# A change to a kernel

A Trainium2 kernel in raw Bass. Each change is traced through the code before it is run; then its result is given, and at the end why.

## The inputs

From the reference program:

~~~python
kernel_name = 'mk_gnn_preln_d2_gnn_r32_9a9099'
~~~

The reference program's inputs, by name, type and shape:

~~~text
x: float32 [50000, 128]
src: int32 [100000]
dst: int32 [100000]
edge_attr_64: float32 [1650000, 64]
L0_gnn_Wl1: float32 [128, 128]
L0_gnn_bl1: float32 [128]
L0_gnn_Wr1: float32 [128, 128]
L0_gnn_Wlh: float32 [2, 128, 128]
L0_gnn_blh: float32 [2, 128]
L0_gnn_Wrh: float32 [2, 128, 128]
L1_gnn_W: float32 [128, 128]
L1_gnn_att_src: float32 [128]
L1_gnn_att_dst: float32 [128]
L1_gnn_bias: float32 [128]
L1_gnn_We: float32 [64, 128]
L1_gnn_be: float32 [128]
~~~

## The kernel

This version passes the check below. Parts that the changes do not touch are left out, as marked.

~~~python
import concourse.bass as bass
from concourse import mybir
from contextlib import ExitStack
F32 = mybir.dt.float32
BF16 = mybir.dt.bfloat16
I32 = mybir.dt.int32
ALU = mybir.AluOpType
ACT = mybir.ActivationFunctionType
AX = mybir.AxisListType
P = 128
N = 50000
E = 100000
D = 128
TILE = 2 * P
NG = -(-N // TILE)
NPAD = NG * TILE
TAIL = N - (NG - 1) * TILE
BEYOND = 1 << 20
NW = 3
SG = 4
NSG = NG // SG
SW = 2 * SG + 1
NWIN = NSG * SW
CH = 5
# ... lines 25 to 35 stand in the diff
NAT_P, NAT = 125, 800
CW = 132
FAR = float(1 << 18)
NOWHERE = -1000.0
BIG = 2.0 ** 126
CUT = 2.0 ** 100
LAYERS = 3
EP = (E // (RUN + 1) + 2) * (RUN + 1)
class Step:
    def __init__(self, i, off):
        if i is not None and off < 0:
            i, off = i - 1, off + UNROLL
        self.i, self.off = i, off
        self.t = off if i is None else UNROLL * i + off
# ... lines 50 to 55 stand in the diff
        own = off // SG * SW + 2 * self.k
        self.w = own if i is None else WRING * i + own
        self.win = [(own + n) % WRING for n in range(NW)]
        self.new = range(0 if self.k == 0 else 1, NW)
    def at(self, d):
        return Step(self.i, self.off + d)
    def uses(self, ring):
        return self.off // ring if self.i is None else (UNROLL // ring) * self.i + self.off // ring
def steps(eng, late, body):
    for t in range(UNROLL):
        body(Step(None, t))
    with eng.Fori(1, NG // UNROLL) as i:
        for off in range(UNROLL):
            body(Step(i, off))
    for t in range(NG // UNROLL * UNROLL, NG + late):
        body(Step(None, t))
def ahead(s, d):
    return [s.at(k) for k in range(d + 1)] if s.i is None and s.t == 0 else [s.at(d)]
def in_phase(q):
    return NG // DEEP + (q < NG % DEEP)
def gathered(q):
    return NW if q % SG == 0 else NW - 1
def columns(n):
    return (P, P + P) if n == 0 else (0, P) if n == SW - 1 else (0, TILE)
def wait(eng, sem, value):
    if not isinstance(value, int) or value > 0:
        eng.wait_ge(sem, value)
class Count:
    def __init__(self, sem):
        self.sem, self.base, self.per, self.i, self.n = sem, 0, 0, 0, 0
    def begin(self, per, i):
        self.per, self.i, self.n = per, i, 0
    def inc(self, instruction, by=1):
# ... lines 89 to 92 left out
    def at(self, n):
        return self.i * self.per + (self.base + n)
# ... lines 95 to 97 left out
def build(nc, x, src, dst, wl1, bl1, wr1, wlh, blh, wrh, w_gat, att_s, att_d, bias, out):
    ctx = ExitStack()
    with ctx:
        def sb(name, shape, dt=F32):
            return ctx.enter_context(nc.sbuf_tensor(name, shape, dt))
# ... lines 103 to 109 left out
        x1_d = nc.dram_tensor("x1_d", [NPAD, D], F32).ap()
        ident = sb("ident", [P, P])
# ... lines 112 to 115 left out
        iota_b = sb("iota_b", [P, TILE], BF16)
# ... lines 117 to 160 left out
        flag = sb("flag", [1, 1], I32)
        place = sb("place", [P, NG, CH])
        vals = sb("vals", [P, NG, CH, 4], BF16)
        cmask = sb("cmask", [P, 2, CH, TILE], BF16)
        placed = sb("placed", [P, NWIN, 4])
# ... lines 166 to 186 stand in the diff
        mv = sb("mv", [P, 2, 2, 2])
        std = sb("std", [P, 2, 2])
# ... lines 189 to 213 stand in the diff
        g_dst = sb("g_dst", [P, CW])
        g_sum = sb("g_sum", [P, CW])
# ... lines 216 to 223 left out
        w_idx = sb("w_idx", [P, 1], I32)
# ... lines 225 to 232 left out
        bank = [ctx.enter_context(nc.psum_tensor(f"bank{i}", [P, 512], F32)) for i in range(8)]
        ps_agg = [bank[0], bank[1]]
# ... lines 235 to 244 stand in the diff
                 "wt_ps wt_cp first_ps idx_g cm_done pl_ps pl_cp prep_end "
# ... lines 246 to 254 stand in the diff
        S = {n: sem(n) for n in names}
        row_ld = [sem(f"row_ld{q}") for q in range(DEEP)]
        def rows_there(eng, g, ph):
            eng.wait_ge(row_ld[g.q], 16 * gathered(g.q) * ((ph - 1) * in_phase(g.q) + g.uses(DEEP) + 1))
        block = ctx.enter_context(nc.Block())
        def tab_rows(t, p):
            return tab[p][bass.ds(t * (2 * TILE), 2 * TILE), :].rearrange("(j p r) d -> p j (r d)", j=2, r=2)
        def node_rows(a, t):
            return a[bass.ds(t * TILE, TILE), :].rearrange("(j p) d -> p j d", j=2)
        def sync_program(eng):
# ... lines 265 to 281 left out
            for to in edges:
                eng.dma_start(to[E:EP].rearrange("(p a) -> p a", p=2), pad[:, :]).then_inc(S["edge_st"], 16)
# ... lines 284 to 287 left out
            eng.wait_ge(S["flag_rdy"], 1)
# ... lines 289 to 293 left out
        def fast_sync(eng):
            def load_x(s):
# ... lines 296 to 298 left out
                else:
                    eng.dma_start(xin[:, s.r, :, :], node_rows(x, s.t)).then_inc(ld, 16)
            def store(o, ph):
                eng.wait_ge(S["g_cp"], ph * NG + o.t + 1)
                eng.wait_ge(S["u_cp"], ph * NG + o.t + 1)
                eng.dma_start(tab_rows(o.t, ph % 2), gu[:, o.r, :, :]).then_inc(S[f"st{o.r}"], 16)
            def phase0(s):
                for g in ahead(s, 2):
                    if g.there:
                        wait(eng, S["h_a"], g.t - RING + 1)
# ... lines 309 to 313 left out
            for ph in range(1, LAYERS + 1):
                ka = (ph - 1) * NG
                for r in range(RING):
                    eng.wait_ge(S[f"st{r}"], 16 * (ph * NG // RING))
                def load(g):
                    wait(eng, S["h_v"], ka + g.t - RING + 1)
                    eng.dma_start(own[:, g.r, :, :], tab_rows(g.t, (ph - 1) % 2)).then_inc(S[f"own_ld{g.r}"], 16)
                    if ph == LAYERS:
                        wait(eng, S["x1_v"], g.t - RING + 1)
                        load_x(g)
                def phase(s):
# ... lines 325 to 329 left out
                    if ph == LAYERS and s.at(-1).there:
                        o = s.at(-1)
                        eng.wait_ge(S["x1b_v"], o.t + 1)
                        eng.dma_start(node_rows(x1_d, o.t), x1b[:, o.b, :, :]).then_inc(S[f"stx{o.b}"], 16)
                    if ph == LAYERS and s.at(-5).there:
                        o = s.at(-5)
                        eng.wait_ge(S["g_cp"], ph * NG + o.t + 1)
                        eng.dma_start(node_rows(tab_c, o.t), gu[:, o.r, :, 0:CW]).then_inc(S[f"st{o.r}"], 16)
                if ph == LAYERS:
                    eng.wait_ge(S["h_a"], NG)
                    eng.wait_ge(S["one_v"], 1)
                steps(eng, 5 if ph == LAYERS else 3, phase)
            for r in range(RING):
                eng.wait_ge(S[f"st{r}"], 16 * ((LAYERS + 1) * NG // RING))
# ... lines 344 to 362 stand in the diff
            g = S["const_g"]
            eng.memset(ident[:, :], 0.0).then_inc(g, 1)
            eng.iota(iota_i[:, :], pattern=[[1, RUN]], base=0, channel_multiplier=0).then_inc(g, 1)
            eng.iota(part_i[:, :], pattern=[[P, 2]], base=0, channel_multiplier=1).then_inc(g, 1)
            eng.memset(xin[:, :, :, :], 0.0).then_inc(g, 1)
            eng.wait_ge(g, 1)
            eng.affine_select(out=ident[:, :], in_=ident[:, :], compare_op=ALU.not_equal, fill=1.0,
                              base=0, pattern=[[-1, P]], channel_multiplier=1).then_inc(g, 1)
            eng.memset(shift_m[:, :], 0.0).then_inc(S["shift_g"], 1)
            eng.wait_ge(S["shift_g"], 1)
            eng.affine_select(out=shift_m[:, :], in_=shift_m[:, :], compare_op=ALU.not_equal, fill=1.0,
                              base=1, pattern=[[-1, HALF]], channel_multiplier=1).then_inc(S["shift_g"], 1)
            eng.memset(rows[:, :, :], 0.0).then_inc(S["zrow"], 1)
# ... lines 376 to 384 left out
            eng.affine_select(out=low[:, :], in_=low[:, :], compare_op=ALU.is_ge, fill=1.0,
                              base=0, pattern=[[1, P]], channel_multiplier=-1).then_inc(S["low_g"], 1)
# ... lines 387 to 389 left out
            for q in range(2):
                eng.indirect_dma_start(out=row_d[:, q, :], out_offset=None,
                                       in_=dst.rearrange("(p a) -> p a", a=NAT),
                                       in_offset=bass.IndirectOffsetOnAxis(ap=row_i[:, q:q + 1], axis=0)
                                       ).then_inc(S["row_ld"], 16)
# ... lines 395 to 397 left out
            for q in range(2):
                for a, to in zip(view, (run_s, run_d)):
                    eng.indirect_dma_start(out=to[:, q, :], out_offset=None, in_=a,
                                           in_offset=bass.IndirectOffsetOnAxis(ap=start_i[:, q:q + 1], axis=1)
                                           ).then_inc(S["run_ld"], 16)
            eng.wait_ge(S["flag_rdy"], 1)
# ... lines 404 to 408 left out
        def fast_gpsimd(eng):
            eng.wait_ge(S["zrow"], 2)
            for ph in range(1, LAYERS + 2):
                ka = (ph - 1) * NG
                for r in range(RING):
                    eng.wait_ge(S[f"st{r}"], 16 * (ph * NG // RING))
                table = tab[(ph - 1) % 2] if ph <= LAYERS else tab_c
                width = D if ph <= LAYERS else CW
                last = 2 * NPAD - 1 if ph <= LAYERS else NPAD - 1
# ... lines 418 to 424 stand in the diff
                        wait(eng, S["pv_done"], s.t - DEEP + 2)
                    if s.i is not None:
# ... lines 427 to 433 stand in the diff
                    eng.wait_ge(S["agg_done"], LAYERS * NG)
                steps(eng, 0, gathers)
        def scalar_program(eng):
            for n in range(7):
                eng.wait_ge(S["wt_ps"], n + 1)
                to = wcat[:, n // 2, (n % 2) * D:(n % 2 + 1) * D] if n < 6 else w_t[:, :]
                eng.activation(to, bank[n][:, 0:P], ACT.Copy).then_inc(S["wt_cp"], 1)
            eng.activation(wg[:, 0:D], w_raw[:, 6, :], ACT.Copy).then_inc(S["wt_cp"], 1)
            eng.wait_ge(S["wt_ps"], 8)
            eng.activation(wg[:, D:D + 2], bank[0][:, 0:2], ACT.Copy).then_inc(S["wg_cp"], 1)
            for q in range(2):
                for k in range(4):
# ... lines 446 to 448 left out
                    to = place[:, :, :].rearrange("p (t u) c -> p t u c", u=2)[:, :, q, :] if k == 0 else \
                        vals[:, :, :, k - 1].rearrange("p (t u) c -> p t u c", u=2)[:, :, q, :]
                    eng.activation(to, view, ACT.Copy).then_inc(S["pl_cp"], 1)
            eng.wait_ge(S["flag_rdy"], 1)
# ... lines 453 to 457 left out
        def fast_scalar(eng):
            def norm_scale(g, k):
                eng.wait_ge(S["ln_v"], k + 1)
                eng.activation(std[:, g.b, :], mv[:, g.b, :, 1], ACT.Sqrt, bias=eps[:, 0:1]).then_inc(S["ln_a"], 1)
            def norm(g, k, kb, tile, at):
                eng.wait_ge(S["nmr_v"], k + 1)
                wait(eng, S["tr_done"], kb + g.t - 1)
                for j in range(2):
                    a = eng.activation(h[:, g.b, j * D:(j + 1) * D], tile[:, at, j, :], ACT.Relu,
                                       bias=nmr[:, g.b, j:j + 1], scale=rstd[:, g.b, j:j + 1])
                a.then_inc(S["h_a"], 1)
            def ht_copy(g, kb):
                eng.wait_ge(S["tr_done"], kb + g.t + 1)
                wait(eng, S["dense_done"], kb + g.t - 1)
                eng.activation(h_t[:, g.b, :], ps_t[g.b][:, 0:2 * P], ACT.Copy).then_inc(S["ht_cp"], 1)
            def g_copy(g, kb, width=D):
                eng.wait_ge(S["dense_done"], kb + g.t + 1)
                wait(eng, S[f"st{g.r}"], 16 * (kb // RING + g.uses(RING)))
                eng.activation(gu[:, g.r, :, 0:width], pair(ps_g[g.b], width, TILE), ACT.Copy).then_inc(S["g_cp"], 1)
            def phase0(s):
# ... lines 478 to 483 left out
                if s.at(-4).there:
                    g_copy(s.at(-4), 0)
# ... lines 486 to 498 stand in the diff
                kb = ph * NG
                def phase(s):
                    if ph == LAYERS and s.at(-2).there:
                        norm(s.at(-2), NG + s.t - 2, kb, x1, s.b)
                    if ph == LAYERS and s.at(-3).there:
                        ht_copy(s.at(-3), kb)
                    o = s.at(-3 if ph < LAYERS else -5)
# ... lines 506 to 512 stand in the diff
                    if ph == LAYERS and s.at(-1).there:
                        norm_scale(s.at(-1), NG + s.t - 1)
# ... lines 515 to 546 stand in the diff
            for n in range(7):
                eng.transpose(bank[n][:, 0:P], w_raw[:, n, :], ident[:, :]).then_inc(S["wt_ps"], 1)
# ... lines 549 to 551 left out
            eng.transpose(bank[7][:, 0:NAT_P], first[:, :], ident[0:NAT_P, 0:NAT_P]).then_inc(S["first_ps"], 1)
# ... lines 553 to 557 left out
            for q in range(2):
                for k in range(4):
# ... lines 560 to 563 left out
                    for c in range(CH):
                        m = eng.transpose(bank[n % 4 + 2][:, c * HALF:(c + 1) * HALF],
                                          qty[:, k, c * P:(c + 1) * P], ident[0:HALF, 0:HALF])
                    m.then_inc(S["prep_p"], 1)
            eng.wait_ge(S["flag_v"], 1)
            eng.matmul(bank[1][0:1, 0:8], ones[:, 0:1], stat[:, :], start=True, stop=True).then_inc(S["flag_ps"], 1)
            eng.wait_ge(S["flag_rdy"], 1)
# ... lines 571 to 575 left out
        def fast_tensor(eng):
            eng.wait_ge(S["pl_cp"], 8)
            def placing(s):
# ... lines 579 to 585 stand in the diff
                    for c in cs:
                        a = (w - BAND[c]) * P
                        m = eng.matmul(to[:, at:at + 3], cmask[:, s.b, c, a:a + P],
                                       vals[:, bass.ds(s.t, 1), c, 0:3].rearrange("p t v -> p (t v)"),
                                       start=(c == cs[0] and (w > 0 or s.k == 0)),
                                       stop=(c == cs[-1] and (w < NW - 1 or s.k == SG - 1)))
                m.then_inc(S["pl_ps"], 1)
            def turn_h(g, kb, ready, n):
                eng.wait_ge(ready, n)
                wait(eng, S["ht_cp"], kb + g.t - 1)
                for j in range(2):
                    m = eng.transpose(ps_t[g.b][:, j * P:(j + 1) * P], h[:, g.b, j * D:(j + 1) * D], ident[:, :])
                m.then_inc(S["tr_done"], 1)
            def dense(g, kb, w_g, w_u, width):
                eng.wait_ge(S["ht_cp"], kb + g.t + 1)
                wait(eng, S["g_cp"], kb + g.t - 1)
                if w_u is not None:
                    wait(eng, S["u_cp"], kb + g.t - 1)
# ... lines 604 to 618 left out
            for ph in range(1, LAYERS + 1):
                kb = ph * NG
                ka = (ph - 1) * NG
                def phase(s):
                    if s.there:
                        eng.wait_ge(S["mask_done"], ka + s.t + 1)
                        wait(eng, S["z_v"], ka + s.t - 1)
                        rows_there(eng, s, ph)
                        for w, j, m0 in ((0, 0, 0), (1, 0, 1), (1, 1, 2), (2, 1, 3)):
                            c0 = P * (1 - m0 % 2)
# ... lines 629 to 631 left out
                            if m0 == 1:
                                eng.wait_ge(S[f"own_ld{s.r}"], 16 * (ka // RING + s.uses(RING) + 1))
                            if m0 % 2:
                                m = eng.matmul(ps_agg[s.b][:, j * TILE:j * TILE + D], ident[:, :],
                                               own[:, s.r, j, 0:D], start=False, stop=True)
                        m.then_inc(S["agg_done"], 1)
                    if ph < LAYERS:
                        if s.at(-1).there:
                            turn_h(s.at(-1), kb, S["h_v"], ka + s.t)
# ... lines 641 to 645 left out
                        if s.at(-4).there:
                            dense(s.at(-4), kb, wg[:, :], None, D + 2)
# ... lines 648 to 689 stand in the diff
            eng.memset(ones[:, :], 1.0).then_inc(S["const_v"], 1)
            eng.memset(eps[:, :], 1e-5).then_inc(S["const_v"], 1)
# ... lines 692 to 697 left out
                eng.wait_ge(S["prep_seq"], seq[0])
            op(eng.tensor_copy(iota[:, :], iota_i[:, :]))
# ... lines 700 to 707 stand in the diff
            op(eng.tensor_scalar(even[:, :], odd_i[:, :], -1.0, 1.0, ALU.mult, ALU.add))
            op(eng.memset(zero4[:, :], 0.0))
            op(eng.memset(lead[:, :], 0.0))
            eng.wait_ge(S["zrow"], 1)
            eng.memset(rows[:, :, D:D + 1], 1.0).then_inc(S["zrow"], 1)
# ... lines 713 to 717 left out
            op(eng.tensor_reduce(stat[0:NAT_P, 0:1], cmp_n[:, :], AX.X, ALU.add))
# ... lines 719 to 731 left out
            eng.wait_ge(S["row_ld"], 32)
# ... lines 733 to 793 left out
            eng.sem_inc(S["flag_v"], 1)
            eng.wait_ge(S["flag_ps"], 1)
# ... lines 796 to 806 left out
            eng.sem_inc(S["flag_rdy"], 1)
# ... lines 808 to 813 left out
        def fast_vector(eng, op):
# ... lines 815 to 834 left out
            def scale(g, k):
# ... lines 836 to 848 left out
            def phase0(s):
                if s.there:
                    eng.wait_ge(S[f"x_ld{s.r}"], 16 * (s.uses(RING) + 1))
# ... lines 852 to 862 left out
            eng.wait_ge(S["prep_end"], NSG)
# ... lines 864 to 871 left out
            def masks(g, to, io, done, w, value):
                if w not in g.new:
                    return
                a, b = columns(2 * g.k + w)
                node = dcol[:, bass.ds(g.w + w, 1)]
                if value is None:
                    m = eng.tensor_scalar(to[:, g.win[w] % MRING, a:b], io[:, a:b], node, None, ALU.is_equal)
                else:
                    m = eng.tensor_scalar(to[:, g.win[w], a:b], io[:, a:b], node, value, ALU.not_equal, ALU.mult)
                if w == NW - 1:
                    m.then_inc(S[done], 1)
            for ph in range(1, LAYERS + 1):
                ka = (ph - 1) * NG
                kb = ph * NG
                if ph == LAYERS:
                    for r in range(RING):
                        eng.wait_ge(S[f"st{r}"], 16 * (ph * NG // RING))
                    eng.memset(gu[:, :, :, D + 2:CW], 1.0).then_inc(S["one_v"], 1)
                def phase(s):
                    def mask_part(w):
                        g = s.at(1)
                        if g.there:
                            if w == 0:
                                wait(eng, S["agg_done"], ka + g.t - 1)
# ... lines 896 to 907 left out
                    if s.there:
                        mask_part(0)
                        inv_t = inv[:, bass.ds(s.t, 1), :].rearrange("p t j -> p (t j)")
                        if ph == 1:
                            eng.wait_ge(S["cnt_v"], k + 1)
                            eng.reciprocal(inv_t, cnt[:, :]).then_inc(S["inv_v"], 1)
# ... lines 914 to 917 left out
                        wait(eng, S["h_v"], k)
# ... lines 919 to 925 left out
                    if s.there:
                        if ph < LAYERS:
                            to = h[:, s.b, :].rearrange("p (j d) -> p j d", j=2)
                            eng.wait_ge(S["tr_done"], kb + s.t - 1)
                        else:
                            to = act[:, :, :]
# ... lines 932 to 936 left out
                    if ph == LAYERS:
                        if s.there:
                            eng.wait_ge(S["h_v"], k + 1)
                            eng.wait_ge(S[f"x_ld{s.r}"], 16 * (NG // RING + s.uses(RING) + 1))
                            wait(eng, S["h_a"], NG + s.t - 1)
                            eng.tensor_tensor(x1[:, s.b, :, :], act[:, :, :], xin[:, s.r, :, :], ALU.add
                                              ).then_inc(S["x1_v"], 1)
                        o = s.at(-1)
                        if o.there:
                            scale(o, NG + o.t)
                            wait(eng, S[f"stx{o.b}"], 16 * o.uses(2))
                            eng.tensor_tensor(x1b[:, o.b, :, :], x1[:, o.b, :, :],
                                              b_bc[:, LAYERS, :].unsqueeze(1).to_broadcast([P, 2, D]), ALU.add
                                              ).then_inc(S["x1b_v"], 1)
# ... lines 951 to 1023 stand in the diff
            return rows_ if w is None else rows_[:, 0:w]
        def node_loop(eng, body):
# ... lines 1026 to 1066 left out
        def general_gpsimd(eng):
            stored = {0: 32, 1: 32, 2: 32, 3: 48}
            v_base = 0
            for ph in range(LAYERS + 1):
# ... lines 1071 to 1075 left out
                with eng.Fori(0, NE) as i:
# ... lines 1077 to 1083 left out
                    eng.sem_inc(S["turn"], 1)
                    for to, frm, c in ((g_row, table, 0), (g_sum, gen_s, 1), (g_dst, table, 1))[:k]:
                        rw.inc(eng.indirect_dma_start(out=to[:, :], out_offset=None, in_=frm,
                                                      in_offset=bass.IndirectOffsetOnAxis(ap=se[:, c:c + 1], axis=0),
                                                      bounds_check=N - 1, oob_is_err=False), 16)
                    eng.wait_ge(S["ge_v"], i * v_n + (v_base + v_n))
                    eng.sem_inc(S["turn"], 1)
# ... lines 1091 to 1095 left out
                    eng.sem_inc(S["turn"], 1)
# ... lines 1097 to 1099 left out
        def general_scalar(eng):
            v_base = m_base = 0
            for ph in range(LAYERS + 2):
                vn = NODE_V[ph]
                mn = NODE_M[ph]
                if ph == LAYERS + 1:
                    with eng.Fori(0, NE) as i:
                        eng.wait_ge(S["ge_v"], i * 18 + (8 * NE * LAYERS + 16))
                        eng.activation(g1[:, 6:7], g1[:, 5:6], ACT.Exp).then_inc(S["ge_a"], 1)
# ... lines 1109 to 1111 left out
                        eng.activation(wide[:, :], bank[2][:, 0:P], ACT.Copy).then_inc(S["ge_a"], 1)
# ... lines 1113 to 1185 left out
        def general_vector(eng):
# ... lines 1187 to 1242 left out
            for ph in range(LAYERS + 2):
# ... lines 1244 to 1251 left out
                def body(t, n):
# ... lines 1253 to 1269 left out
                    elif ph <= LAYERS:
# ... lines 1271 to 1275 left out
                        to = g_node[:, 0:D] if ph < LAYERS else wide[:, :]
# ... lines 1277 to 1324 left out
~~~

## The check

Each version is built for the chip and then run in the instruction-level simulator with its race detector on. The run must end, and the outputs must be finite and agree with the reference within bounds. A version can fail by a data race, a semaphore race, a deadlock, NaN or inf, wrong values, a read of memory that it has not written, or a refusal by the build. The simulator fills memory that was never written with NaN and refuses most reads of bytes that still belong to an earlier tile.

## Change 1, to the kernel above

~~~diff
--- before.py
+++ after.py
@@ -25,11 +25,13 @@
 RUN = CH * P
 BAND = [0, 0, 1, 1, 1]
 HALF = NG // 2
-UNROLL = 8
+UNROLL = 12
 WRING = UNROLL // SG * SW
-MRING = 6
+MRING = SW
 RING = 4
-DEEP = 8
+DEEP = 12
+GRING = UNROLL // SG
+NRING = 6
 NT = -(-N // P)
 NE = -(-E // P)
 TAIL_T = N - (NT - 1) * P
@@ -50,6 +52,8 @@
         self.b = off % 2
         self.r = off % RING
         self.q = off % DEEP
+        self.n = off % NRING
+        self.g = off // SG % GRING
         self.there = i is not None or 0 <= off < NG
         self.last = i is None and off == NG - 1
         self.k = off % SG
@@ -166,21 +170,22 @@
         idx = sb("idx", [P, NWIN], I32)
         dcol = sb("dcol", [P, NWIN])
         empty = sb("empty", [P, NWIN])
-        ibuf = sb("ibuf", [P, DEEP, NW], I32)
+        ibuf = sb("ibuf", [P, GRING, SW], I32)
         rows = sb("rows", [P, WRING, CW])
-        own = sb("own", [P, RING, 2, 2 * D])
+        sage = sb("sage", [P, 26 * D * 2])
+        own = sage[:, 0:2048].rearrange("p (r j d) -> p r j d", r=RING, j=2)
         xin = sb("xin", [P, RING, 2, D])
         mask = sb("mask", [P, MRING, TILE])
-        h = sb("h", [P, 2, 2 * D])
-        h_t = sb("h_t", [P, 2, 2 * P])
-        gu = sb("gu", [P, RING, 2, 2 * D])
+        gu = sage[:, 2048:4096].rearrange("p (r j d) -> p r j d", r=RING, j=2)
+        h = sage[:, 4096:4608].rearrange("p (b d) -> p b d", b=2)
+        h_t = sage[:, 4608:5120].rearrange("p (b d) -> p b d", b=2)
+        act = sage[:, 5120:5376].rearrange("p (j d) -> p j d", j=2)
+        zed = sage[:, 5376:5632].rearrange("p (j d) -> p j d", j=2)
+        x1 = sage[:, 5632:6144].rearrange("p (b j d) -> p b j d", b=2, j=2)
+        x1b = sage[:, 6144:6656].rearrange("p (b j d) -> p b j d", b=2, j=2)
         early = gu[0:HALF, :, :, :].rearrange("p r j d -> p (r j d)")
         w_hi = early[:, 0:RUN]
         w_d = early[:, RUN:3 * RUN].rearrange("p (q e) -> p q e", q=2)
-        act = sb("act", [P, 2, D])
-        zed = sb("zed", [P, 2, D])
-        x1 = sb("x1", [P, 2, 2, D])
-        x1b = sb("x1b", [P, 2, 2, D])
         cnt = sb("cnt", [P, 2])
         inv = sb("inv", [P, NG, 2])
         bst = sb("bst", [P, 2, 6])
@@ -189,25 +194,29 @@
         rstd = sb("rstd", [P, 2, 2])
         nmr = sb("nmr", [P, 2, 2])
         own_c = sb("own_c", [P, DEEP, 2, CW])
-        x1c = sb("x1c", [P, DEEP, 2, D])
         cut = sb("cut", [P, WRING, TILE], BF16)
-        ident_b = sb("ident_b", [P, P], BF16)
-        ident_2 = sb("ident_2", [P, P])
-        node_of = sb("node_of", [P, 2, 4 * P])
-        mx = sb("mx", [P, 2])
-        top = sb("top", [P, 2])
-        zs = sb("zs", [P, 2, 2])
-        adm = sb("adm", [P, 2, 3, 2])
-        dself = sb("dself", [P, 2, 2])
-        pself = sb("pself", [P, 2, 2])
-        own_p = sb("own_p", [P, 2, 2, D + 3])
-        ez = sb("ez", [P, NW])
-        el = sb("el", [P, NW])
-        ed = sb("ed", [P, 2, NW])
-        prob = sb("prob", [P, 2, 4 * P])
+        prob = sage[:, 0:2304].rearrange("p (w n) -> p w n", w=SW)
+        node_of = sage[:, 2304:3840].bitcast(BF16).rearrange("p (r e) -> p r e", r=NRING)
+        x1c = sage[:, 3840:5376].rearrange("p (r j d) -> p r j d", r=NRING, j=2)
+        res = sage[:, 5376:5888].rearrange("p (b j d) -> p b j d", b=2, j=2)
+        part_o = sage[:, 5888:6144].rearrange("p (j d) -> p j d", j=2)
+        score = mask
+        mx = sb("mx", [P, 2 * SG])
+        top = sb("top", [P, 2 * SG])
+        zs = sb("zs", [P, 2, 2 * SG])
+        lead_s = sb("lead_s", [P, 2 * SG])
+        adm = sb("adm", [P, 2 * SG, 2])
+        adm_r = sb("adm_r", [P, 2 * SG, 2])
+        adm_b = sb("adm_b", [P, 2 * SG, 2, 3], BF16)
+        dself = sb("dself", [P, 2 * SG])
+        pself = sb("pself", [P, 2 * SG])
+        pself_2 = sb("pself_2", [P, GRING, 2 * SG])
+        edge_v = sb("edge_v", [P, SW, 2])
+        ez = sb("ez", [P, SW])
+        el = sb("el", [P, SW])
+        ed = sb("ed", [P, GRING, SW])
         dsum = sb("dsum", [P, 2])
         rden = sb("rden", [P, 2])
-        res = sb("res", [P, 2, 2, D])
         low = sb("low", [P, P])
         se = sb("se", [P, 2], I32)
         g_row = sb("g_row", [P, CW])
@@ -235,10 +244,10 @@
         ps_t = [bank[2], bank[3]]
         ps_g = [bank[4], bank[5]]
         ps_u = [bank[6], bank[7]]
-        ps_place = [bank[0], bank[1]]
+        ps_place = [bank[0][:, 0:TILE], bank[1][:, 0:TILE], bank[0][:, TILE:2 * TILE]]
         ps_z = [bank[0], bank[1]]
-        ps_e = [bank[4], bank[5]]
-        ps_o = [bank[6], bank[7]]
+        ps_e = bank[2]
+        ps_o = bank[4:8]
         def pair(bk, w=D, stride=D):
             return bk[:, 0:2 * stride].rearrange("p (j w) -> p j w", j=2)[:, :, 0:w]
         names = ("const_g const_v prep_v prep_p prep_ld nat_ld nxt_ld wt_ld row_ld run_ld "
@@ -246,9 +255,9 @@
                  "x_ld0 x_ld1 x_ld2 x_ld3 own_ld0 own_ld1 own_ld2 own_ld3 ibuf_cp mask_done agg_done cnt_v inv_v "
                  "z_v h_v ln_v ln_a rs_v nmr_v h_a tr_done ht_cp dense_done g_cp u_cp st0 st1 st2 "
                  "st3 x1_v x1b_v stx0 stx1 "
-                 "one_v turn cl0 cl1 cl2 cl3 cl4 cl5 cl6 cl7 cut_v zm_done mx_v mt_a ad_a nm_v br_done ed_v "
-                 "ls_v pf_a os_a pr_a "
-                 "pv_done res_v cs_v es_v cd_v bn_v out0 out1 zrow ident_bv flag_v flag_ps wg_cp flag_rdy "
+                 "one_v turn cl0 cl1 cl2 cl3 cl4 cl5 cl6 cl7 cl8 cl9 cl10 cl11 cx0 cx1 cx2 cx3 cx4 cx5 cut_v sc_a zm_done "
+                 "mx_v mt_a ad_a fs_v pf_a br_done hs_v pr_a t1_v "
+                 "pv_done res_v cd_v bn_v out0 out1 zrow flag_v flag_ps wg_cp flag_rdy "
                  "ge_ld0 ge_rows0 ge_st0 ge_ld1 ge_rows1 ge_st1 ge_ld2 ge_rows2 ge_st2 ge_ld3 ge_rows3 ge_st3 "
                  "gn_ld0 gn_st0 gn_ld1 gn_st1 gn_ld2 gn_st2 gn_ld3 gn_st3 gn_ld4 gn_st4 ge_v ge_a ge_m gn_v gn_a "
                  "gn_m low_g edge_st prep_seq turn_v turn_s chain_v chain_ps shift_g").split()
@@ -344,19 +353,22 @@
             for b in range(2):
                 eng.wait_ge(S[f"stx{b}"], 16 * (NG // 2))
             def phase_c(s):
-                for g in ahead(s, 3):
+                for g in ahead(s, 4):
                     if g.there:
                         wait(eng, S["res_v"], g.t - DEEP + 1)
                         eng.dma_start(own_c[:, g.q, :, :], node_rows(tab_c, g.t)).then_inc(S[f"cl{g.q}"], 16)
-                        eng.dma_start(x1c[:, g.q, :, :], node_rows(x1_d, g.t)).then_inc(S[f"cl{g.q}"], 16)
-                o = s.at(-3)
+                g = s.at(-3)
+                if g.there:
+                    wait(eng, S["res_v"], g.t - NRING + 1)
+                    eng.dma_start(x1c[:, g.n, :, :], node_rows(x1_d, g.t)).then_inc(S[f"cx{g.n}"], 16)
+                o = s.at(-8)
                 if o.there:
                     eng.wait_ge(S["res_v"], o.t + 1)
                     if o.last:
                         eng.dma_start(out[N - TAIL:N, :], res[0:TAIL, o.b, 0, :]).then_inc(S[f"out{o.b}"], 16)
                     else:
                         eng.dma_start(node_rows(out, o.t), res[:, o.b, :, :]).then_inc(S[f"out{o.b}"], 16)
-            steps(eng, 3, phase_c)
+            steps(eng, 8, phase_c)
             for b in range(2):
                 eng.wait_ge(S[f"out{b}"], 16 * NG // 2)
         def gpsimd_program(eng):
@@ -418,7 +430,7 @@
                 def gathers(s):
                     if not s.there:
                         return
-                    eng.wait_ge(S["ibuf_cp"], ka + s.t + 1)
+                    eng.wait_ge(S["ibuf_cp"], (ph - 1) * NSG + s.uses(SG) + 1)
                     if ph <= LAYERS:
                         wait(eng, S["agg_done"], ka + s.t - DEEP + 2)
                     else:
@@ -427,7 +439,8 @@
                         eng.sem_inc(S["turn"], 1)
                     for w in s.new:
                         eng.indirect_dma_start(out=rows[:, s.win[w], 0:width], out_offset=None, in_=table,
-                                               in_offset=bass.IndirectOffsetOnAxis(ap=ibuf[:, s.q, w:w + 1], axis=0),
+                                               in_offset=bass.IndirectOffsetOnAxis(
+                                                   ap=ibuf[:, s.g, 2 * s.k + w:2 * s.k + w + 1], axis=0),
                                                bounds_check=last, oob_is_err=False
                                                ).then_inc(row_ld[s.q], 16)
                 if ph == LAYERS + 1:
@@ -486,13 +499,15 @@
                 o = s.at(-2)
                 if o.there and o.k == SG - 1:
                     eng.wait_ge(S["pl_ps"], o.t + 1)
-                    eng.activation(placed[:, bass.ds(o.w - 2 * o.k, SW), :].rearrange("p w v -> p (w v)"),
-                                   ps_place[o.off // SG % 2][:, 0:SW * 4], ACT.Copy).then_inc(S["prep_end"], 1)
+                    eng.activation(placed[:, bass.ds(o.w - 2 * o.k, SW), 0:3],
+                                   ps_place[o.g][:, 0:SW * 4].rearrange("p (w v) -> p w v", v=4)[:, :, 0:3],
+                                   ACT.Copy).then_inc(S["prep_end"], 1)
             steps(eng, 4, phase0)
             def idx_copy(g, ph):
-                wait(eng, row_ld[g.q], 16 * gathered(g.q) * ((ph - 1) * in_phase(g.q) + g.uses(DEEP)))
-                n0 = g.new[0]
-                eng.activation(ibuf[:, g.q, n0:NW], idx[:, bass.ds(g.w + n0, NW - n0)], ACT.Copy,
+                for n in range(SG):
+                    f = g.at(n)
+                    wait(eng, row_ld[f.q], 16 * gathered(f.q) * ((ph - 1) * in_phase(f.q) + f.uses(DEEP)))
+                eng.activation(ibuf[:, g.g, :], idx[:, bass.ds(g.w, SW)], ACT.Copy,
                                scale=1.0 if ph <= LAYERS else 0.5).then_inc(S["ibuf_cp"], 1)
             eng.wait_ge(S["idx_g"], 1)
             for ph in range(1, LAYERS + 1):
@@ -506,7 +521,7 @@
                     if o.there:
                         g_copy(o, kb, D if ph < LAYERS else D + 2)
                     for g in ahead(s, 4):
-                        if g.there:
+                        if g.there and g.k == 0:
                             idx_copy(g, ph)
                     if ph < LAYERS and s.at(-1).there:
                         ht_copy(s.at(-1), kb)
@@ -515,32 +530,36 @@
                 steps(eng, 5 if ph == LAYERS else 3, phase)
             def phase_c(s):
                 for g in ahead(s, 4):
-                    if g.there:
+                    if g.there and g.k == 0:
                         idx_copy(g, LAYERS + 1)
                 if s.there:
-                    eng.wait_ge(S[f"cl{s.q}"], 32 * (s.uses(DEEP) + 1))
-                    wait(eng, S["br_done"], s.t - 1)
-                    eng.activation(adm[:, s.b, 0, :], own_c[:, s.q, :, D + 1], ACT.Copy).then_inc(S["ad_a"], 1)
+                    eng.wait_ge(S["cut_v"], s.t + 1)
+                    rows_there(eng, s, LAYERS + 1)
+                    wait(eng, S["zm_done"], s.t - 2)
+                    for w in s.new:
+                        a, b = columns(2 * s.k + w)
+                        m = eng.activation(score[:, 2 * s.k + w, a:b], cut[:, s.win[w], a:b], ACT.Identity,
+                                           bias=rows[:, s.win[w], D:D + 1])
+                    m.then_inc(S["sc_a"], 1)
                 o = s.at(-1)
                 if o.there:
-                    eng.wait_ge(S["nm_v"], o.t + 1)
-                    eng.activation(pself[:, o.b, :], dself[:, o.b, :], ACT.Exp).then_inc(S["pf_a"], 1)
-                    eng.wait_ge(S["pf_a"], o.t + 1)
-                    wait(eng, S["pv_done"], o.t - 1)
-                    for j in range(2):
-                        a = eng.activation(own_p[:, o.b, j, :], own_c[:, o.q, j, 0:D + 3], ACT.Copy,
-                                           scale=pself[:, o.b, j:j + 1])
-                    a.then_inc(S["os_a"], 1)
-                    eng.wait_ge(S["ed_v"], o.t + 1)
-                    for w, at, n, c0 in ((0, 0, P, P), (1, P, TILE, 0), (2, 3 * P, P, 0)):
-                        a = eng.activation(prob[:, o.b, at:at + n], cut[:, o.win[w], c0:c0 + n], ACT.Exp,
-                                           bias=ed[:, o.b, w:w + 1])
-                    a.then_inc(S["pr_a"], 1)
-                if s.there:
-                    eng.wait_ge(S["mx_v"], s.t + 1)
-                    eng.activation(node_of[:, s.b, :], ps_z[s.b][:, :], ACT.Identity, scale=1.0 / CUT,
+                    eng.wait_ge(S["zm_done"], o.t + 1)
+                    wait(eng, S["br_done"], o.uses(SG) - 1)
+                    eng.activation(node_of[:, o.n, :], ps_z[o.b][:, :], ACT.Identity, scale=1.0 / CUT,
                                    bias=ones[:, 0:1]).then_inc(S["mt_a"], 1)
-            steps(eng, 1, phase_c)
+                    if s.k == 0:
+                        eng.wait_ge(S["fs_v"], 10 * o.uses(SG) + 5)
+                        eng.activation(pself[:, :], dself[:, :], ACT.Exp).then_inc(S["pf_a"], 1)
+                o = s.at(-5)
+                if o.there:
+                    eng.wait_ge(S["hs_v"], 4 * o.uses(SG) + 4)
+                    wait(eng, S["pv_done"], o.t - 2)
+                    for w in o.new:
+                        a, b = columns(2 * o.k + w)
+                        m = eng.activation(prob[:, 2 * o.k + w, a:b], cut[:, o.win[w], a:b], ACT.Exp,
+                                           bias=ed[:, o.g, 2 * o.k + w:2 * o.k + w + 1])
+                    m.then_inc(S["pr_a"], 1)
+            steps(eng, 5, phase_c)
         def tensor_program(eng):
             eng.wait_ge(S["const_g"], 5)
             eng.wait_ge(S["wt_ld"], 16 * 13)
@@ -579,7 +598,7 @@
                 eng.wait_ge(S["cm_done"], s.t + 1)
                 if s.k == 0:
                     wait(eng, S["prep_end"], s.uses(SG) - 1)
-                to = ps_place[s.off // SG % 2]
+                to = ps_place[s.g]
                 for w in range(NW):
                     cs = [c for c in range(CH) if w - BAND[c] in (0, 1)]
                     at = 4 * (2 * s.k + w)
@@ -648,42 +667,41 @@
                 steps(eng, 5 if ph == LAYERS else 3, phase)
             eng.wait_ge(S["g_cp"], (LAYERS + 1) * NG)
             eng.wait_ge(S["z_v"], LAYERS * NG)
-            eng.wait_ge(S["ident_bv"], 2)
             def phase_c(s):
                 if s.there:
-                    eng.wait_ge(S["cut_v"], s.t + 1)
+                    eng.wait_ge(S["sc_a"], s.t + 1)
                     wait(eng, S["mt_a"], s.t - 1)
-                    rows_there(eng, s, LAYERS + 1)
-                    for w, j, m0 in ((0, 0, 0), (1, 0, 1), (1, 1, 2), (2, 1, 3)):
-                        to = ps_z[s.b][:, m0 * P:(m0 + 1) * P]
-                        c0 = P * (1 - m0 % 2)
-                        eng.matmul(to, rows[:, s.win[w], D:D + 1].to_broadcast([P, P]), ident[:, :],
-                                   start=True, stop=False)
-                        m = eng.matmul(to, cut[:, s.win[w], c0:c0 + P], ident_b[:, :], start=False, stop=True)
+                    wait(eng, S["mx_v"], s.t - 1)
+                    for j in range(2):
+                        for n in range(2):
+                            m = eng.transpose(ps_z[s.b][:, j * TILE + n * P:j * TILE + (n + 1) * P],
+                                              score[:, 2 * s.k + j + n, (1 - n) * P:(2 - n) * P], ident[:, :])
                     m.then_inc(S["zm_done"], 1)
-                o = s.at(-1)
-                if o.there:
-                    eng.wait_ge(S["mt_a"], o.t + 1)
-                    eng.wait_ge(S["ad_a"], o.t + 1)
-                    eng.wait_ge(S["nm_v"], o.t + 1)
-                    wait(eng, S["ed_v"], o.t - 1)
-                    for w, j, m0 in ((0, 0, 0), (1, 0, 1), (1, 1, 2), (2, 1, 3)):
-                        m = eng.matmul(ps_e[o.b][:, 2 * w:2 * w + 2], node_of[:, o.b, m0 * P:(m0 + 1) * P],
-                                       adm[:, o.b, 0:2, j], start=(m0 != 2), stop=(m0 != 1))
-                    m.then_inc(S["br_done"], 1)
-                o = s.at(-2)
+                o = s.at(-6)
                 if o.there:
                     eng.wait_ge(S["pr_a"], o.t + 1)
-                    wait(eng, S["res_v"], o.t - 1)
-                    eng.wait_ge(S["os_a"], o.t + 1)
-                    for w, j, m0 in ((0, 0, 0), (1, 0, 1), (1, 1, 2), (2, 1, 3)):
-                        to = ps_o[o.b][:, j * TILE:j * TILE + D + 3]
-                        eng.matmul(to, prob[:, o.b, m0 * P:(m0 + 1) * P], rows[:, o.win[w], 0:D + 3],
-                                   start=(m0 % 2 == 0), stop=False)
-                        if m0 % 2:
-                            m = eng.matmul(to, ident_2[:, :], own_p[:, o.b, j, :], start=False, stop=True)
+                    wait(eng, S["res_v"], o.t - SG + 1)
+                    for j in range(2):
+                        for n in range(2):
+                            m = eng.matmul(ps_o[o.k][:, j * TILE:j * TILE + D + 3],
+                                           prob[:, 2 * o.k + j + n, (1 - n) * P:(2 - n) * P],
+                                           rows[:, o.win[j + n], 0:D + 3], start=(n == 0), stop=(n == 1))
                     m.then_inc(S["pv_done"], 1)
-            steps(eng, 2, phase_c)
+                o = s.at(-1)
+                if o.there and s.k == 0:
+                    eng.wait_ge(S["mt_a"], o.t + 1)
+                    eng.wait_ge(S["fs_v"], 10 * o.uses(SG) + 10)
+                    wait(eng, S["hs_v"], 4 * o.uses(SG))
+                    for w in range(SW):
+                        for h in (w - 1, w):
+                            if 0 <= h < 2 * SG:
+                                f = o.at(h // 2 - SG + 1)
+                                at = (h % 2) * TILE + (w - h) * P
+                                m = eng.matmul(ps_e[:, 6 * w:6 * w + 6], node_of[:, f.n, at:at + P],
+                                               adm_b[:, h, :, :].rearrange("p v k -> p (v k)"),
+                                               start=(h == max(w - 1, 0)), stop=(h == min(w, 2 * SG - 1)))
+                    m.then_inc(S["br_done"], 1)
+            steps(eng, 6, phase_c)
         def vector_program(eng):
             eng.memset(pad[:, :], BEYOND)
             eng.memset(d_nxt[:, :], N).then_inc(S["const_v"], 1)
@@ -700,8 +718,6 @@
             op(eng.tensor_copy(part[:, :], part_i[:, :]))
             op(eng.tensor_scalar(iota_c[:, :], iota[:, 0:NW * P], -128.0, None, ALU.add))
             op(eng.tensor_scalar(iota_b[:, :], iota[:, 0:TILE], 0.0, None, ALU.add))
-            eng.tensor_copy(ident_b[:, :], ident[:, :]).then_inc(S["ident_bv"], 1)
-            eng.tensor_scalar(ident_2[:, :], ident[:, :], 2.0, None, ALU.mult).then_inc(S["ident_bv"], 1)
             op(eng.tensor_scalar(thr[:, 0:1], part[:, 0:1], 2.0 * TILE, None, ALU.mult))
             op(eng.tensor_scalar(thr[:, 1:2], part[:, 0:1], 2.0 * TILE, float(TILE), ALU.mult, ALU.add))
             op(eng.tensor_scalar(odd_i[:, :], part_i[0:HALF, 0:1], 1, None, ALU.bitwise_and))
@@ -951,73 +967,114 @@
                             shift(o, NG + o.t)
                 steps(eng, 4 if ph == LAYERS else 3, phase)
             def phase_c(s):
-                o, f = s.at(-1), s.at(-3)
-                k = s.t
-                oc = own_c[:, s.q, :, :]
                 def cut_part(g, w):
-                    if w == 0:
-                        wait(eng, S["pr_a"], g.t - DEEP + 2)
-                    masks(g, cut, iota_b, "cut_v", w, -CUT)
+                    if g.there:
+                        if w == 0:
+                            wait(eng, S["pr_a"], g.t - DEEP + 2)
+                        masks(g, cut, iota_b, "cut_v", w, -CUT)
                 if s.i is None and s.t == 0:
                     for g in (s, s.at(1)):
                         for w in range(NW):
                             cut_part(g, w)
+                o = s.at(-1)
+                front = o.there and s.k == 0
+                if front:
+                    for n in range(SG):
+                        f = s.at(n - SG)
+                        eng.wait_ge(S[f"cl{f.q}"], 16 * (f.uses(DEEP) + 1))
+                    q0 = s.at(-SG).q
+                    oc = own_c[:, q0:q0 + SG, :, :].rearrange("p r j c -> p (r j) c")
+                    base = 10 * o.uses(SG)
+                    fs = S["fs_v"]
+                    wait(eng, S["br_done"], o.uses(SG))
+                    eng.wait_ge(S["mx_v"], o.t + 1)
+                    eng.tensor_tensor(top[:, :], mx[:, :], oc[:, :, D], ALU.max).then_inc(fs, 1)
+                    wait(eng, S["pf_a"], o.uses(SG))
+                    eng.tensor_tensor(zs[:, 1, :], oc[:, :, D], oc[:, :, D + 1], ALU.add)
+                    eng.tensor_copy(adm[:, :, 0], oc[:, :, D + 1])
+                cut_part(s.at(2), 0)
+                if front:
+                    eng.wait_ge(fs, base + 1)
+                    eng.tensor_tensor(zs[:, 0, :], top[:, :], oc[:, :, D + 1], ALU.add).then_inc(fs, 1)
+                cut_part(s.at(2), 1)
+                if front:
+                    eng.wait_ge(fs, base + 2)
+                    eng.scalar_tensor_tensor(adm[:, :, 1], zs[:, 0, :], 0.2, zs[:, 0, :], ALU.mult, ALU.max
+                                             ).then_inc(fs, 1)
+                    eng.scalar_tensor_tensor(lead_s[:, :], zs[:, 1, :], 0.2, zs[:, 1, :], ALU.mult, ALU.max
+                                             ).then_inc(fs, 1)
+                cut_part(s.at(2), 2)
+                if front:
+                    eng.wait_ge(fs, base + 4)
+                    eng.tensor_tensor(dself[:, :], lead_s[:, :], adm[:, :, 1], ALU.subtract).then_inc(fs, 1)
+                    eng.tensor_copy(adm_b[:, :, :, 0], adm[:, :, :]).then_inc(fs, 1)
+                r = s.at(-7)
+                ps_r = ps_o[r.k]
+                if r.there:
+                    eng.wait_ge(S["pv_done"], r.t + 1)
+                    if r.k == 0:
+                        eng.wait_ge(S["fs_v"], 10 * r.uses(SG) + 10)
+                    eng.scalar_tensor_tensor(dsum[:, :], pair(ps_r, D + 3, TILE)[:, :, D + 2], 1e-16,
+                                             pself_2[:, r.g, 2 * r.k:2 * r.k + 2], ALU.add, ALU.add
+                                             ).then_inc(S["cd_v"], 1)
+                if front:
+                    eng.wait_ge(fs, base + 6)
+                    eng.tensor_tensor(adm_r[:, :, :], adm[:, :, :], adm_b[:, :, :, 0], ALU.subtract).then_inc(fs, 1)
+                if r.there:
+                    wait(eng, S["res_v"], r.t)
+                    for j in range(2):
+                        m = eng.scalar_tensor_tensor(part_o[:, j, :], own_c[:, r.q, j, 0:D],
+                                                     pself_2[:, r.g, 2 * r.k + j:2 * r.k + j + 1],
+                                                     ps_r[:, j * TILE:j * TILE + D], ALU.mult, ALU.add)
+                    m.then_inc(S["t1_v"], 1)
+                if front:
+                    eng.wait_ge(fs, base + 7)
+                    eng.tensor_copy(adm_b[:, :, :, 1], adm_r[:, :, :]).then_inc(fs, 1)
+                if r.there:
+                    eng.wait_ge(S["cd_v"], 2 * r.t + 1)
+                    eng.reciprocal(rden[:, :], dsum[:, :]).then_inc(S["cd_v"], 1)
+                if front:
+                    eng.wait_ge(fs, base + 8)
+                    eng.tensor_tensor(adm_b[:, :, :, 2], adm_r[:, :, :], adm_b[:, :, :, 1], ALU.subtract
+                                      ).then_inc(fs, 1)
+                    eng.wait_ge(S["pf_a"], o.uses(SG) + 1)
+                    eng.tensor_scalar(pself_2[:, o.g, :], pself[:, :], 2.0, None, ALU.mult).then_inc(fs, 1)
+                b = s.at(-2)
+                back = b.there and s.k == 1
+                pse = ps_e[:, 0:6 * SW]
+                hs = S["hs_v"]
+                if back:
+                    at = 4 * b.uses(SG)
+                    w0 = b.win[0] - 2 * b.k
+                    eng.wait_ge(S["br_done"], b.uses(SG) + 1)
+                    eng.tensor_reduce(edge_v[:, :, :].rearrange("p w v -> p (w v)"),
+                                      pse.rearrange("p (a k) -> p a k", k=3), AX.X, ALU.add).then_inc(hs, 1)
                 if s.there:
-                    eng.wait_ge(S[f"cl{s.q}"], 32 * (s.uses(DEEP) + 1))
-                    eng.tensor_tensor(zs[:, 1, :], oc[:, :, D], oc[:, :, D + 1], ALU.add).then_inc(S["cs_v"], 1)
-                    eng.wait_ge(S["zm_done"], k + 1)
-                    eng.tensor_reduce(mx[:, :], ps_z[s.b][:, :].rearrange("p (j e) -> p j e", j=2), AX.X, ALU.max
-                                      ).then_inc(S["mx_v"], 1)
-                if o.there:
-                    pse = ps_e[o.b][:, 0:2 * NW].rearrange("p (w v) -> p w v", w=NW)
-                    eng.wait_ge(S["br_done"], o.t + 1)
-                    eng.tensor_tensor(ez[:, :], rows[:, o.win[0]:o.win[0] + NW, D], pse[:, :, 0], ALU.add
-                                      ).then_inc(S["es_v"], 1)
-                if s.there:
-                    eng.wait_ge(S["mx_v"], k + 1)
-                    eng.tensor_tensor(top[:, :], mx[:, :], oc[:, :, D], ALU.max).then_inc(S["cs_v"], 1)
-                if o.there:
-                    eng.wait_ge(S["es_v"], 2 * o.t + 1)
-                    eng.scalar_tensor_tensor(el[:, :], ez[:, :], 0.2, ez[:, :], ALU.mult, ALU.max
-                                             ).then_inc(S["es_v"], 1)
-                if s.there:
-                    eng.wait_ge(S["cs_v"], 3 * k + 2)
-                    eng.tensor_tensor(zs[:, 0, :], top[:, :], oc[:, :, D + 1], ALU.add).then_inc(S["cs_v"], 1)
-                if o.there:
-                    eng.wait_ge(S["es_v"], 2 * o.t + 2)
-                    wait(eng, S["pr_a"], o.t - 1)
-                    eng.tensor_tensor(ed[:, o.b, :], el[:, :], pse[:, :, 1], ALU.subtract).then_inc(S["ed_v"], 1)
-                if s.there:
-                    eng.wait_ge(S["cs_v"], 3 * k + 3)
-                    wait(eng, S["br_done"], k - 1)
-                    eng.scalar_tensor_tensor(adm[:, s.b, 1:3, :], zs[:, :, :], 0.2, zs[:, :, :], ALU.mult, ALU.max
-                                             ).then_inc(S["ls_v"], 1)
-                if s.at(2).there:
-                    cut_part(s.at(2), 0)
-                if s.there:
-                    eng.wait_ge(S["ls_v"], k + 1)
-                    wait(eng, S["pf_a"], k - 1)
-                    eng.tensor_tensor(dself[:, s.b, :], adm[:, s.b, 2, :], adm[:, s.b, 1, :], ALU.subtract
-                                      ).then_inc(S["nm_v"], 1)
-                if f.there:
-                    eng.wait_ge(S["pv_done"], f.t + 1)
-                    eng.tensor_scalar(dsum[:, :], pair(ps_o[f.b], D + 3, TILE)[:, :, D + 2], 1e-16, None, ALU.add
-                                      ).then_inc(S["cd_v"], 1)
-                if s.at(2).there:
-                    cut_part(s.at(2), 1)
-                if f.there:
-                    eng.wait_ge(S["cd_v"], 2 * f.t + 1)
-                    eng.reciprocal(rden[:, :], dsum[:, :]).then_inc(S["cd_v"], 1)
-                if s.at(2).there:
-                    cut_part(s.at(2), 2)
-                if f.there:
-                    eng.wait_ge(S["cd_v"], 2 * f.t + 2)
-                    wait(eng, S[f"out{f.b}"], 16 * f.uses(2))
-                    for j in range(2):
-                        m = eng.scalar_tensor_tensor(res[:, f.b, j, :], ps_o[f.b][:, j * TILE:j * TILE + D],
-                                                     rden[:, j:j + 1], x1c[:, f.q, j, :], ALU.mult, ALU.add)
+                    eng.wait_ge(S["zm_done"], s.t + 1)
+                    eng.tensor_reduce(mx[:, 2 * s.k:2 * s.k + 2], ps_z[s.b][:, :].rearrange("p (j e) -> p j e", j=2),
+                                      AX.X, ALU.max).then_inc(S["mx_v"], 1)
+                if back:
+                    eng.wait_ge(hs, at + 1)
+                    eng.tensor_tensor(ez[:, :], rows[:, w0:w0 + SW, D], edge_v[:, :, 0], ALU.add).then_inc(hs, 1)
+                if r.there:
+                    eng.wait_ge(S["cd_v"], 2 * r.t + 2)
+                    eng.wait_ge(S["t1_v"], r.t + 1)
+                    eng.wait_ge(S[f"cx{r.n}"], 16 * (r.uses(NRING) + 1))
+                    wait(eng, S[f"out{r.b}"], 16 * r.uses(2))
+                    m = eng.scalar_tensor_tensor(res[:, r.b, 0, :], part_o[:, 0, :], rden[:, 0:1],
+                                                 x1c[:, r.n, 0, :], ALU.mult, ALU.add)
+                if back:
+                    eng.wait_ge(hs, at + 2)
+                    eng.scalar_tensor_tensor(el[:, :], ez[:, :], 0.2, ez[:, :], ALU.mult, ALU.max).then_inc(hs, 1)
+                if r.there:
+                    m = eng.scalar_tensor_tensor(res[:, r.b, 1, :], part_o[:, 1, :], rden[:, 1:2],
+                                                 x1c[:, r.n, 1, :], ALU.mult, ALU.add)
                     m.then_inc(S["res_v"], 1)
-            steps(eng, 3, phase_c)
+                if back:
+                    eng.wait_ge(hs, at + 3)
+                    wait(eng, S["pr_a"], b.t - DEEP + 1)
+                    eng.tensor_tensor(ed[:, b.g, :], el[:, :], edge_v[:, :, 1], ALU.subtract).then_inc(hs, 1)
+            steps(eng, 7, phase_c)
         NODE_V, NODE_M, NODE_A = (4, 5, 5, 12, 12), (0, 2, 2, 4, 0), (2, 1, 1, 4, 1)
         def tile_of(a, t, w=None):
             rows_ = a[bass.ds(t * P, P), :] if not isinstance(t, int) else a[t * P:(t + 1) * P, :]
~~~

### Trace

1. Hunks in order.
- Constants: `UNROLL` 12, `WRING` 27, `MRING` 9, `DEEP` 12, `GRING` 3, `NRING` 6; `Step` gains `n`, `g`.
- `ibuf` per group; `own, gu, h, h_t, act, zed, x1, x1b` become views of `sage`.
- `prob, node_of, x1c, res, part_o` alias `sage`; `score = mask`; per-group `mx, adm, adm_b, ed, pself_2`.
- PSUM: `ps_place` three halves of banks 0, 1, 0; `ps_e` bank 2; `ps_o` banks 4 to 7.
- Semaphores `cl8..11, cx0..5, sc_a, fs_v, hs_v, t1_v` added.
- Sync `phase_c`: new lags, `x1c` load on its own.
- GpSimd gathers wait on `ibuf_cp` per group.
- Scalar: `placed` copy, `idx_copy` per group, new `phase_c`.
- Tensor: `ps_place[s.g]`, `ident_bv` wait removed, new `phase_c`.
- Vector: `ident_b`, `ident_2` removed, new `phase_c`.

2. Numbers. NG = 196, NSG = 49. Static steps 0..11, `Fori` 1..15, tail from 192. Tail offsets: 192 % 12 = 0, 192//4 % 3 = 0, `win` 48·9 % 27 = 0, which continues the loop's rings. `NG // RING` = 49 and `NG // 2` = 98 stay exact. The `sage` views end at 6656 = 26·128·2.

3. `ps_place`. Groups use banks 0, 1, 0, 0, 1, 0. Are groups 2 and 3 in bank 0 at once? Group 3's first matmul (step 12) waits `prep_end >= s.uses(SG) - 1` = 2, which covers the copies of groups 0 and 1 only. Scalar reads `ps_place[2]` after `pl_ps >= 12`, while tensor may be writing `ps_place[0]`. The Trainium skill, "PSUM — Partial Sum Buffer", states that two engines on one bank and quadrant collide even on disjoint columns. A possible bank conflict, in phase 0, dependent on timing; the rest of the `placing` surroundings is left out.

4. Gathers and `ibuf`. Group G needs `ibuf_cp >= (ph-1)·49 + G + 1`; scalar increments once per group, 49 per phase. `idx_copy` for G waits for the `row_ld` counts of the four steps 12 earlier, the readers of slot `g.g`. For phase 2, group 1, q = 4: `in_phase(4)` = 16 uses, the last at step 184 (group 46, slot 1). Counts match. The rows ring is guarded by `agg_done >= ka + t - 10`.

5. Aliases at the phase change, vector side. Vector's `part_o` and `res` writes follow `pv_done`, far downstream of tensor's `g_cp >= 4·NG` wait. Sync's `x1c` loads over `gu`, `h`, `h_t`, `act` come after its waits on all `st{r}` and `stx{b}`. `node_of` (over `gu` slots 0 to 3) is written after `zm_done`; that chain runs `sc_a`, `rows_there(…, 4)`, GpSimd's `st{r} >= 16·(4·49)`, so the stores of `gu` are complete. `score` over `mask` rests on the same chain plus `agg_done >= LAYERS·NG`. These close.

6. `score` ring. Step t writes slots 2k+w; slot 2 is written at k = 0, read by tensor at k = 0 and k = 1. Step 4 writes slots 0 to 2 and waits `zm_done >= 2`, so steps 0 and 1 have finished reading. Step 5 writes 3, 4 (read by steps 1, 2) and waits `>= 3`. Step 7 writes 7, 8 (read by step 3), waits `>= 5`. Ordered. `prob` follows the same pattern with `pv_done >= o.t - 2`.

7. `ps_z` readers. Tensor writes `ps_z[s.b]` after `mt_a >= t-1` and `mx_v >= t-1`, which covers both readers of step t-2. The readers of step t themselves:
- vector: `eng.wait_ge(S["zm_done"], s.t + 1)` then `tensor_reduce(mx…, ps_z[s.b][:, :]…)`.
- scalar: `eng.wait_ge(S["zm_done"], o.t + 1)`, `wait(br_done, o.uses(SG) - 1)`, then `activation(node_of…, ps_z[o.b][:, :]…)`.
The removed block had `eng.wait_ge(S["mx_v"], s.t + 1)` ahead of the scalar read. Does something replace it? For t = 0 scalar's step 1 waits `cut_v >= 2` (given at vector's step 0 start, before the reduce), `rows_there`, no `zm_done` wait for scores, then `zm_done >= 1`; `br_done >= -1` is skipped. For t = 5, scalar step 6 waits `cut_v >= 7`, made in vector step 4, and `zm_done >= 4` then `>= 6`, which imply only `mx_v >= 4`. Nothing orders the two reads. Both are released by the same increment of `zm_done`, and both span all 512 columns and 128 partitions of one bank. The same skill page counts a ScalarE read against a VectorE read as a collision. They are unordered on every one of 196 steps. At t = 0 scalar also needs rows of step 1, so actual overlap in time varies, but the missing order does not.

8. `node_of` ring of 6. Step 6 writes slot 0, read by the `br_done` matmuls of group 0 (tensor step 4, `f` = steps 0..3). The wait is `br_done >= 6//4 - 1` = 0, skipped. Other order: scalar step 7 waits `zm_done >= 7`; tensor increments that in step 6, after step 4's matmuls in program order, and the Trainium skill, "TensorE: Matmul & The Clock Gate", states matmuls complete in order. Step 8 writes slot 2 after `zm_done >= 9`. Closed through `zm_done`.

9. Deadlock test. Tensor step 4 waits `fs_v >= 10`. Vector step 4 gives ten increments (1+1+2+2+1+1+1+1), the last after `pf_a >= 1`; scalar step 4 gives it after `fs_v >= 5`, needing before that `cut_v >= 5` (vector step 2) and `zm_done >= 4`. Vector step 5 waits `br_done >= 1`, gives `hs_v` 4. Scalar step 5 waits `hs_v >= 4` for o = 0, after its `sc_a` and `mt_a` increments; vector step 5 needs `zm_done >= 6`, from `sc_a >= 6`, `mt_a >= 4`, `mx_v >= 4`, all earlier. Gathers of step t need `pv_done >= t-10`; `pv_done` for o comes at step o+6. Tail: last front at 196, back at 197, residual at 202 < 203. No cycle.

10. Same-engine items on vector. `zs[:, 1]` and `adm[:, :, 0]` carry no increment of their own; the next `fs` increment (base+2) follows them on the FIFO queue and is awaited before their reads. `mx` columns are rewritten in step 4 after waits on `fs`. `dsum` is rewritten after `cd_v >= 2·r.t+2` of the prior step. `ps_o[o.k]` waits `res_v >= o.t - 3`, covering step o.t-4. `ps_e` has vector as only reader, guarded by `hs_v`.

11. Operands. Each `scalar_tensor_tensor` has one PSUM tensor input. `adm_b` writes bf16 into SBUF with step 3; the `ps_e` matmul has both operands bf16. Space falls through the aliasing; the total cannot be formed from the printed lines.

12. Weighing. No build refusal or deadlock follows from the printed lines. First met is the possible bank-0 conflict of step 3 at group 3 of phase 0. Certain as a missing order is step 7, the scalar and vector reads of `ps_z` after the `mx_v` wait was dropped. Both fall under a data race as PSUM bank conflicts; the doubt is whether the detector reports cross-engine bank overlap without a shared written byte. The forecast is a data race.

Verdict before the run: it fails with a data race (chance of passing: 30 in 100).

### Result

The version failed with a data race.

~~~text
PsumBankConflict: PSUM bank conflict (core 0): PE WRITE(bank0) and the earlier Activation READ(bank0) both use PSUM bank 0, partitions 0-31, and nothing orders them: the earlier instruction is Activation instruction #78 and engine PE is only synchronized with Activation instructions through #75.
Prior Instruction I-3848 : ACT Activation out=[dt.float32@placed_set:R[Activation_tmp_3846][[1764, 128], [4, 9], [1, 3]]] in=[dt.float32@bank0_set+256:[[512, 128], [4, 9], [1, 3]], 0, 1, 0] func=ActivationFunctionType.Copy  update:S[prep_end]++1
Current Instruction I-6220 :  PE Matmult out=[dt.float32@bank0_set:[[512, 128], [1, 3]]] in=[dt.bfloat16@vals_set:R[PE_tmp_6218][[3920, 128], [1, 3]], dt.bfloat16@cmask_set:[[2560, 128], [1, 128]]] start_tensor_calc=True stop_tensor_calc=False tile_size=(128, 128) tile_position=(0, 0) 
~~~

## Trying a fix

Step 3 found it: bank0_set+256 is `ps_place[2]`, read by Activation #78; the matmul starts `ps_place[0]`, with PE synchronized through #75. Slot 0 must also await the preceding group's `prep_end`. Step 7's unordered `ps_z` reads are the same slip: `mx_v` must precede the scalar read.

~~~diff
--- before.py
+++ after.py
@@ -545,4 +545,5 @@
                 if o.there:
                     eng.wait_ge(S["zm_done"], o.t + 1)
+                    eng.wait_ge(S["mx_v"], o.t + 1)
                     wait(eng, S["br_done"], o.uses(SG) - 1)
                     eng.activation(node_of[:, o.n, :], ps_z[o.b][:, :], ACT.Identity, scale=1.0 / CUT,
@@ -598,5 +599,5 @@
                 eng.wait_ge(S["cm_done"], s.t + 1)
                 if s.k == 0:
-                    wait(eng, S["prep_end"], s.uses(SG) - 1)
+                    wait(eng, S["prep_end"], s.uses(SG) if s.g == 0 else s.uses(SG) - 1)
                 to = ps_place[s.g]
                 for w in range(NW):
~~~

Group 3 now waits for `prep_end` 3, the copy of group 2; slots 1 and 2 already wait far enough. The reduction of step t precedes scalar's read in step t + 1, without a printed cycle. The main risk is a deadlock in phase 0, if scalar needs tensor work placed after the stalled matmul in left-out lines. PE already synchronizing through #75 makes that unlikely. No memory is added. Chance of passing: 77 in 100.

The patched version passed the check.

The run confirms that the two waits pass the check; it was not on a chip. The `prep_end` hunk cures the reported conflict, giving up overlap between group G-1's copy and a slot 0 group's first matmul. Neither hunk was tested alone, so the run does not show whether the check needs the `mx_v` hunk. "The same slip" is wrong: the `prep_end` wait kept a count that the new bank order outgrew, while the `mx_v` wait was dropped. "unordered `ps_z` reads" is too wide: `hs_v >= 4` already orders t = 5. The phase 0 deadlock estimate guessed at left-out lines. Tensor's `mx_v` wait is now implied by `mt_a`.

## Why change 1 failed

Before the change, `off // SG % 2` alternated the banks, so group G-2 was the last earlier user of group G's bank and `prep_end >= s.uses(SG) - 1` covered its copy.

The Trainium skill, "PSUM — Partial Sum Buffer", gives the rule: two engines on one bank and quadrant collide even on disjoint columns. A chip would be harmed when the two overlap in time, with `PSUM_COLLISION` and wrong reads (not run).

The trace in hindsight. The forecast was right. Step 3 decided it, and step 12 placed it first but called it only "possible"; the message shows the order missing. The result settles step 12's doubt for a write against a read on disjoint columns; no run reported read against read.

Step 7 is false in "Nothing orders the two reads" for t = 5 and in "every one of 196 steps". Scalar step 5 waits `hs_v >= 4`, whose last increment comes after vector's step 5 reduce, and scalar reads `ps_z` for t = 5 in step 6. That orders t = 5, 9, …, 193, which is 48 steps, leaving at most 148. The patched version orders them all with `mx_v >= o.t + 1`. Step 11 is false in "Each `scalar_tensor_tensor` has one PSUM tensor input": in vector's new `phase_c` only those that write `dsum` and `part_o` read PSUM, the others there read SBUF alone, and none has two PSUM inputs. Step 3 rested partly on left-out lines around `placing`.

To carry over. When a PSUM ring changes its slot count or packs two slots into one bank, list the bank of each successive use, across the wrap, and check that the writer's wait covers the last use by another engine of that bank in the quadrants it writes, not only of that slot.
